# A change to a kernel

A Trainium2 kernel in raw Bass. Each change is traced through the code before it is run; then its result is given, and at the end why.

## The inputs

From the reference program:

~~~python
kernel_name = 'mk_decoder_preln_d2_seqx_r8_ce5e76'
~~~

The reference program's inputs, by name, type and shape:

~~~text
x: float32 [4, 256, 256]
ctx_512: float32 [4, 256, 64]
L0_attn_w_project: float32 [768, 256]
L0_attn_w_out: float32 [256, 256]
L0_xattn_W_k: float32 [64, 64]
L0_xattn_b_k: float32 [64]
L0_xattn_ln_gamma: float32 [256]
L0_xattn_ln_beta: float32 [256]
L0_ffn_w1: float32 [1024, 256]
L0_ffn_w2: float32 [1024, 256]
L0_ffn_w3: float32 [256, 1024]
L1_attn_Wq: float32 [256, 256]
L1_attn_Wk: float32 [256, 64]
L1_attn_Wv: float32 [256, 64]
L1_attn_Wproj: float32 [256, 256]
L1_xattn_Wq: float32 [2048, 256]
L1_xattn_w_kc_q: float32 [16, 128, 192]
L1_xattn_w_kc_kv: float32 [16, 128, 64]
L1_xattn_W_qr: float32 [16, 192, 64]
L1_xattn_W_kr: float32 [16, 64, 64]
L1_xattn_Wo: float32 [256, 2048]
L1_ffn_gate_w: float32 [32, 256]
L1_ffn_gate_bias: float32 [32]
L1_ffn_w1: float32 [32, 256, 128]
L1_ffn_w2: float32 [32, 128, 256]
L1_ffn_w3: float32 [32, 256, 128]
L1_ffn_shared_gate: float32 [256, 256]
L1_ffn_shared_up: float32 [256, 256]
L1_ffn_shared_down: float32 [256, 256]
~~~

## The kernel

This version passes the check below. Parts that the changes do not touch are left out, as marked.

~~~python
from contextlib import ExitStack
import concourse.bass as bass
from concourse import mybir
F32 = mybir.dt.float32
BF16 = mybir.dt.bfloat16
F32R = mybir.dt.float32r
U32 = mybir.dt.uint32
ALU = mybir.AluOpType
ACT = mybir.ActivationFunctionType
AX = mybir.AxisListType
P = 128
D = 256
NB = 4
SEQ = 256
KD = D // P
NT = NB * SEQ // P
NH = 16
HD = D // NH
# ... lines 19 to 26 left out
NE = 32
TOPK = 4
# ... lines 29 to 32 left out
CAP = 2 * (2 * 128 * TOPK // NE)
EC = 8
NC = NE // EC
SLOTS = EC * CAP
KS = SLOTS // P
STAGES = 6
class Steps:
    def __init__(self, eng, sem):
        self.eng, self.sem, self.done, self.shift = eng, sem, 0, 0
    def mark(self, ins):
        ins.then_inc(self.sem, 1)
        self.done += 1
    def wait(self):
        self.eng.wait_ge(self.sem, self.shift + self.done)
    def wait_apart(self, scrap):
        self.wait()
        self.eng.memset(scrap, 0.0)
    def loop(self, i, first, per):
        self.shift, self.done, self.first, self.per = i * per + first, 0, first, per
    def end(self, count, name):
        assert self.done == self.per, (name, "increments in an iteration:", self.done)
        self.shift, self.done = 0, self.first + count * self.per
# ... lines 55 to 62 left out
def build(nc, a, out):
    ctx = ExitStack()
    with ctx:
        def sb(name, shape, dt=F32):
            return ctx.enter_context(nc.sbuf_tensor(name, shape, dt))
# ... lines 68 to 74 stand in the diff
        X = sb("X", [P, NT, D])
        ident = sb("ident", [P, P])
        ident_h = sb("ident_h", [P, P], BF16)
        causal = sb("causal", [P, P])
        causal_h = sb("causal_h", [P, P], BF16)
        head_rows = sb("head_rows", [P, 8])
# ... lines 81 to 86 stand in the diff
        veps = sb("veps", [P, 2])
        rstd = sb("rstd", [P, 2])
        xns = sb("xns", [P, 2, 2, D])
        xn = xns[:, 0]
        xnTs = sb("xnTs", [P, 2, KD, SEQ])
        xnT = xnTs[:, 0]
        wqkv1 = sb("wqkv1", [P, KD, 384])
        wo1 = sb("wo1", [P, KD, D])
# ... lines 95 to 103 left out
        work = sb("work", [P, 14 * 512])
# ... lines 105 to 118 left out
        gamma = sb("gamma", [P, D])
        beta = sb("beta", [P, D])
        ctb = sb("ctb", [DC, SEQ])
        kvT = sb("kvT", [DC, SEQ])
        kvj = sb("kvj", [P, 2, DC])
        outT = sb("outT", [DC, SEQ])
# ... lines 125 to 131 stand in the diff
        s1 = w_ff[:, 0:2048].rearrange("p (k n) -> p k n", k=KD)
        s2 = w_ff[:, 2048:4096].rearrange("p (k n) -> p k n", k=KD)
        s3 = w_ff[:, 4096:6144].rearrange("p (k n) -> p k n", k=FF // P)
# ... lines 135 to 143 stand in the diff
        grcp = sb("grcp", [P, 2, 16])
        gscl = sb("gscl", [P, 2, 16])
        xq = xn
# ... lines 147 to 153 stand in the diff
        wo_x = raw[:, 8192:12288].rearrange("p (h n) -> p h n", h=NH)
        wqr = raw[0:64, 12288:15360].rearrange("p (h n) -> p h n", h=NH)
        wkr = raw[0:64, 15360:16384].rearrange("p (h n) -> p h n", h=NH)
# ... lines 157 to 160 left out
        kvr = at("kvr", [P, NT, 2, DC], 10240)
        kk = at("kk", [P, NB, 2, SEQ], 0, F32R)
        zz = at("zz", [P, 2, SEQ], 8192, F32R)
# ... lines 164 to 168 left out
        px = work[:, 3840:4864].rearrange("p (i r n) -> p i r n", i=2, r=2)
        pxT = work[:, 4864:5888].rearrange("p (i k n) -> p i k n", i=2, k=2)
# ... lines 171 to 179 stand in the diff
        su = sb("su", [P, KD, FS])
        sd = sb("sd", [P, KD, D])
        later = sb("later", [P, 128 + 32 + 64 + 16])
        before = later[:, 0:128]
# ... lines 184 to 194 stand in the diff
        gs = work[:, 1792:1824].rearrange("p (t g) -> p t g", t=NT)
        cmp_a = work[:, 1824:1952].rearrange("p (t g k) -> p t g k", t=NT, g=NG)
# ... lines 197 to 205 left out
        wrcp = work[:, 4040:4048]
        wgt = work[:, 4048:4304].rearrange("p (t e) -> p t e", t=NT)
        keep = work[:, 4304:4560].rearrange("p (t e) -> p t e", t=NT)
        posm = work[:, 4560:4816].rearrange("p (t e) -> p t e", t=NT)
# ... lines 210 to 220 left out
        setup = sem("setup")
# ... lines 222 to 225 left out
        xn_ready = sem("xn_ready")
        xnTp_ready = sem("xnTp_ready")
        xnT_ready = sem("xnT_ready")
        x_done = sem("x_done")
# ... lines 230 to 248 left out
        y_ready = sem("y_ready")
# ... lines 250 to 293 left out
        pxT_ready = sem("pxT_ready")
        cx_psum = sem("cx_psum")
# ... lines 296 to 316 stand in the diff
        ob_psum = sem("ob_psum")
        ob_ready = sem("ob_ready")
# ... lines 319 to 322 left out
        def _(sp):
            def load(dst, src, s):
                sp.dma_start(dst, src).then_inc(s, 16)
# ... lines 326 to 372 left out
            sp.wait_ge(x_done, NB * STAGES + (NC * NT // 2 if STAGES > 5 else 0))
            sp.dma_start(out.rearrange("(t p) d -> p t d", p=P), X[:]).then_inc(s_out, 16)
            sp.wait_ge(s_out, 16)
        @block.gpsimd
        def _(pool):
            pool.memset(ones[:], 1.0).then_inc(setup, 1)
# ... lines 379 to 385 stand in the diff
                                   ALU.add).then_inc(veps_s, 1)
                pool.wait_ge(veps_s, n + 1)
                pool.tensor_tensor(rstd[:], veps[:], halfneg[:], ALU.pow).then_inc(rstd_s, 1)
            def norm(n):
                rstd_of(n, 1e-5, mv_ready, veps_ready, rstd_ready)
            def attention(l):
                for u, b, j in slots():
                    v = u + 2
                    if 0 <= v < UNITS:
# ... lines 395 to 399 left out
                        for e in range(2):
                            pool.tensor_tensor(kM[:, v % 2, e, :], kT[:, (v // PAIRS) % 2, g, :],
                                               head_rows[:, 2 * pj + e:2 * pj + e + 1].to_broadcast([P, SEQ]),
                                               ALU.mult).then_inc(kM_ready[l], 1)
# ... lines 404 to 407 left out
            if STAGES > 1:
                pool.wait_ge(s_ctx, 7 * 16)
                with pool.Fori(0, NB) as b:
                    pool.tensor_copy(ctb[:].unsqueeze(1), ctxT[:, bass.ts(b, 1), :]).then_inc(ctb_ready, 1)
# ... lines 412 to 418 left out
            if STAGES > 4:
                norm(4 * NB)
                for u, b, h in cross_slots():
                    v = u + 1
                    if 0 <= v < CROSS:
# ... lines 424 to 426 left out
                        for f in range(2):
                            pool.tensor_tensor(qx_r[:, v % 2, f], qx_c[:, v % 2, f], qx_s[:, v % 2, 1 - f],
                                               ALU.add).then_inc(qx_ready, 1)
# ... lines 430 to 448 stand in the diff
            def copy_xnT(n):
                act.wait_ge(xnTp_ready, n + 1)
                act.activation(xnT[:], bank[:, 7, :].rearrange("p (k n) -> p k n", k=KD), ACT.Copy).then_inc(xnT_ready, 1)
            def attention(l):
# ... lines 453 to 466 left out
                shared = bank[:, 7, :].rearrange("p (k n) -> p k n", k=KD)
                for u, b, j in slots():
                    if 0 <= u + 1 < UNITS:
                        exps(u + 1)
                    if 0 <= u < UNITS:
# ... lines 472 to 474 left out
                        act.activation(probT[:, u % 2, 4:6, :], bank[:, 5, 0:256].rearrange("p (m n) -> p m n", m=2),
                                       ACT.Copy).then_inc(pT5_ready[l], 1)
# ... lines 477 to 504 left out
            if STAGES > 2:
# ... lines 506 to 512 left out
                with act.Fori(0, NB) as b:
                    copy_xnT(b + 2 * NB)
                    for r in range(2):
                        for c in range(2):
                            act.wait_ge(hid_psum, b * 4 + (2 * r + c + 1))
                            act.activation(gate_f[:, r, c * 512:(c + 1) * 512], bank[:, 2 * c, :], ACT.Silu,
                                           scale=wmean[:, 0:1]).then_inc(gate_ready, 1)
# ... lines 520 to 526 left out
            if STAGES > 4:
# ... lines 528 to 535 left out
                for g in range(PAIRS // 2):
                    act.wait_ge(fold_psum, NH + NH // 4 + g + 1)
                    act.activation(Cx[:, 2 * g:2 * g + 2], bank[:, g % 2, :].rearrange("p (j n) -> p j n", j=2),
                                   ACT.Copy).then_inc(fold_act, 1)
                act.wait_ge(kvrT_psum, 1)
                act.activation(kk[:, :, 0, :], bank[:, 5:7, :].rearrange("p a (b n) -> p (a b) n", b=2), ACT.Copy).then_inc(kk_lead, 1)
                copy_xnT(4 * NB)
                for u, b, h in cross_slots():
                    w = u - 4
                    if w >= 0 and w % 2 == 1:
                        j = w // 2
                        act.wait_ge(cT_psum, j + 1)
                        act.activation(cT[:, j % 2], bank[:, 2, 256:512], ACT.Copy).then_inc(cT_ready, 1)
# ... lines 549 to 557 left out
                    if 0 <= u < CROSS:
# ... lines 559 to 561 left out
                        act.activation(zz[:, u % 2], bank[:, 2, 0:SEQ], ACT.Copy).then_inc(z_ready, 1)
                    if 0 <= w < CROSS:
# ... lines 564 to 566 left out
                        act.activation(pxT[:, w % 2], bank[:, 5, :].rearrange("p (k n) -> p k n", k=2), ACT.Copy).then_inc(pxT_ready, 1)
                    if h == 8 and 0 <= b < NB - 1:
                        act.wait_ge(xnTp_ready, 4 * NB + b + 2)
# ... lines 570 to 598 stand in the diff
            dve.tensor_copy(ident_h[:], ident[:]).then_inc(casts, 1)
            dve.tensor_copy(causal_h[:], causal[:]).then_inc(casts, 1)
            dve.wait_ge(s_x, 16)
            def norm(n, b, st):
                for r in range(2):
                    st.mark(dve.bn_stats(stat[:, r, :], X[:, bass.ts(b, 2), :][:, r, :]))
                st.wait_apart(scrap[:])
                for r in range(2):
                    dve.bn_aggr(mv[:, r, :], stat[:, r, :]).then_inc(mv_ready, 1)
                dve.wait_ge(mv_ready, 2 * n + 2)
                dve.wait_ge(rstd_ready, n + 1)
                for r in range(2):
                    dve.tensor_scalar(xn[:, r, :], X[:, bass.ts(b, 2), :][:, r, :], mv[:, r, 0:1], rstd[:, r:r + 1],
                                      ALU.subtract, ALU.mult).then_inc(xn_ready, 1)
            def add_y(n, b, col, scale=None):
                dve.wait_ge(y_ready, n + 1)
                xb = X[:, bass.ts(b, 2), :]
                y = col.rearrange("p (r n) -> p r n", r=2)
                if scale is None:
                    dve.tensor_tensor(xb, y, xb, ALU.add).then_inc(x_done, 1)
                else:
                    dve.scalar_tensor_tensor(xb, y, scale, xb, ALU.mult, ALU.add).then_inc(x_done, 1)
            def attention(l, st):
                def row_max(u):
                    i = u % 2
                    for r in range(2):
                        dve.wait_ge(s_ready[l], 2 * u + r + 1)
                        n = SEQ if r else P
                        dve.tensor_reduce(nmax[:, i, 2 * r:2 * r + 2],
                                          bank[:, 2 * i + r, 0:2 * n].rearrange("p (e n) -> p e n", e=2),
                                          AX.X, ALU.max, negate=True).then_inc(max_ready[l], 1)
# ... lines 630 to 642 left out
                def rope(n, r):
                    dve.wait_ge(proj[1], 4 * n + r + 1)
                    src = bank[:, 7, 0:320].rearrange("p (h n) -> p h n", n=HD)
# ... lines 646 to 690 left out
            if STAGES > 1:
                st = Steps(dve, dve_steps[1])
                with dve.Fori(0, NB) as b:
# ... lines 694 to 719 left out
                    for r in range(2):
                        xb = X[:, bass.ts(b, 2), :][:, r, :]
# ... lines 722 to 780 left out
            if STAGES > 3:
                dve.wait_ge(s_w1, 4 * 16)
                dve.wait_ge(x_done, 3 * NB)
                attention(1, Steps(dve, dve_steps[3]))
            if STAGES > 4:
                dve.wait_ge(s_wx, 10 * 16)
                st = Steps(dve, dve_steps[4])
                src = ctxk[:].rearrange("p (b r) n -> p b r n", b=NB)
                dve.tensor_tensor(kv_c, src, cosk[:].unsqueeze(1).to_broadcast([P, NB, 2, DC]), ALU.mult).then_inc(kv_parts, 1)
                for f in range(2):
                    o = DC // 2 * f
                    dve.tensor_tensor(kv_s[:, :, :, o:o + 32], src[:, :, :, 32 - o:64 - o],
                                      sink[:, :, o:o + 32].unsqueeze(1).to_broadcast([P, NB, 2, 32]), ALU.mult).then_inc(kv_parts, 1)
                dve.wait_ge(kv_parts, 3)
                for e in range(2):
                    dve.tensor_tensor(kvr[:, :, e, :], kv_c.rearrange("p b r n -> p (b r) n"),
                                      kv_s.rearrange("p b r n -> p (b r) n"), ALU.add).then_inc(kvr_ready, 1)
                def cross_stats(b):
                    for r in range(2):
                        st.mark(dve.bn_stats(stat[:, r, :], X[:, 2 * b + r, :]))
                    st.wait()
                    for r in range(2):
                        dve.bn_aggr(mv[:, r, :], stat[:, r, :]).then_inc(mv_ready, 1)
                def cross_apply(b):
                    dve.wait_ge(mv_ready, 2 * (4 * NB + b) + 2)
                    dve.wait_ge(rstd_ready, 4 * NB + b + 1)
# ... lines 807 to 812 stand in the diff
                dve.wait_ge(kk_lead, 1)
                dve.tensor_tensor(kk[:, :, 1, :], bank[:, 5:7, :].rearrange("p a (b n) -> p (a b) n", b=2),
                                  kk[:, :, 0, :].bitcast(F32), ALU.subtract).then_inc(kk_ready, 1)
                for u, b, h in cross_slots():
                    w = u - 1
                    if 0 <= w < CROSS:
                        dve.wait_ge(sx_ready, w + 1)
                        dve.tensor_reduce(nmax[:, w % 2, 0:2], bank[:, 3 + w % 2, :].rearrange("p (r n) -> p r n", r=2),
                                          AX.X, ALU.max, negate=True).then_inc(mx_ready, 1)
                    w = u + 1
                    if w < CROSS:
# ... lines 824 to 827 left out
                        dve.tensor_tensor(qx_c[:, w % 2], q, cosq[:], ALU.mult).then_inc(qx_cs, 1)
                        dve.tensor_tensor(qx_s[:, w % 2], q, sinq[:], ALU.mult).then_inc(qx_cs, 1)
                    if 0 <= u < CROSS:
                        dve.wait_ge(z_ready, u + 1)
                        dve.tensor_tensor(zz[DC:P, u % 2], bank[DC:P, 2, 0:SEQ], zz[DC:P, u % 2].bitcast(F32),
                                          ALU.subtract).then_inc(z_split, 1)
                    w = u - 2
                    if 0 <= w < CROSS:
# ... lines 836 to 841 left out
                        st.wait()
                        dve.tensor_tensor(cn[:, j % 2, :, e * DC:(e + 1) * DC],
                                          bank[:, 6, 0:256].rearrange("p (r n) -> p r n", r=2)[:, :, e * DC:(e + 1) * DC],
                                          rsum[:, :, k:k + 1].to_broadcast([P, 2, DC]), ALU.mult).then_inc(cn_ready, 1)
                    if 0 <= b < NB - 1:
                        if h == 4:
# ... lines 848 to 871 stand in the diff
                step(dve.tensor_tensor(scb, sc, gbias[:].unsqueeze(1).to_broadcast([P, NT, NE]), ALU.add))
# ... lines 873 to 878 stand in the diff
                own = gs.unsqueeze(3).to_broadcast([P, NT, NG, NG])
                st.mark(dve.tensor_tensor(cmp_a, other, own, ALU.is_gt))
                step(dve.tensor_tensor(cmp_b, other, own, ALU.is_equal))
                step(dve.tensor_tensor(cmp_b, cmp_b, earlier.rearrange("p (g k) -> p g k", g=NG).unsqueeze(1).to_broadcast(
                    [P, NT, NG, NG]), ALU.mult))
                step(dve.tensor_tensor(cmp_a, cmp_a, cmp_b, ALU.add))
                step(dve.tensor_reduce(rank, cmp_a.rearrange("p t g k -> p (t g) k"), AX.X, ALU.add))
                step(dve.tensor_scalar(rank, rank, 2.0, None, ALU.is_lt))
# ... lines 887 to 898 stand in the diff
                                              idx_f[:, t, 0:TOPK].unsqueeze(1).to_broadcast([P, NE, TOPK]), ALU.is_equal))
# ... lines 900 to 905 stand in the diff
                    if t < NT - 1:
                        step(dve.tensor_tensor(seen[:, t], seen[:, t - 1], mask[:, t - 1], ALU.add))
                    else:
                        dve.tensor_tensor(seen[:, t], seen[:, t - 1], mask[:, t - 1], ALU.add).then_inc(mask_ready, 1)
                step(dve.tensor_tensor(wgt, sc, mask, ALU.mult))
                step(dve.tensor_reduce(wsum, wgt, AX.X, ALU.add))
# ... lines 912 to 941 stand in the diff
            mm, tr = pe.matmul, pe.transpose
            pe.wait_ge(s_const, 3 * 16)
            pe.wait_ge(casts, 2)
            def turn_xn(n, ready=None, count=None, then=None):
                pe.wait_ge(xn_ready if ready is None else ready, 2 * n + 2 if ready is None else count)
                for k in range(KD):
                    for r in range(2):
                        o = tr(bank[:, 7, k * SEQ + r * P:k * SEQ + (r + 1) * P], xn[:, r, k * P:(k + 1) * P], ident[:])
                o.then_inc(xnTp_ready, 1)
                if then:
                    then()
                pe.wait_ge(xnT_ready, n + 1)
            def attention(l):
                def score(u):
# ... lines 956 to 962 left out
                    for r in range(2):
# ... lines 964 to 967 left out
                        mm(view[:, :, n - P:n], ident_h[:], causal_h[:].unsqueeze(1).to_broadcast([P, 2, P]),
                           start=False, stop=True, skip_group_check=True).then_inc(s_ready[l], 1)
# ... lines 970 to 1067 left out
            if STAGES > 1:
                pe.wait_ge(s_ctx, 7 * 16)
                with pe.Fori(0, NB) as b:
                    pe.wait_ge(ctb_ready, b + 1)
                    for r in range(2):
                        mm(bank[:, 1, r * DC:(r + 1) * DC], ctb[:, r * P:(r + 1) * P], wk[:], start=True, stop=True,
                           skip_group_check=True)
                    mm(bank[0:DC, 0, 0:SEQ], wk[:], ctb[:], start=True, stop=True).then_inc(kv_psum, 1)
                    turn_xn(b + NB)
                    pe.wait_ge(kvj_ready, b + 1)
                    for k in range(2):
                        o = mm(bank[0:DC, 2, 0:SEQ], kvj[:, k, :], xnT[:, k, :], start=(k == 0), stop=(k == 1))
# ... lines 1080 to 1082 left out
                    for r in range(2):
                        o = mm(bank[:, 3, r * SEQ:(r + 1) * SEQ], outT[:, r * P:(r + 1) * P], kvT[:], start=True, stop=True,
# ... lines 1085 to 1091 stand in the diff
                with pe.Fori(0, NB) as b:
                    turn_xn(b + 2 * NB, xq_ready, b + 1)
                    def hidden(r):
                        for c in range(2):
                            if r == 1:
                                pe.wait_ge(hid_used, b * 4 + (c + 1))
                            for w, src in enumerate((s1, s2)):
# ... lines 1099 to 1115 left out
                    o.then_inc(y_ready, 1)
# ... lines 1117 to 1119 left out
            if STAGES > 4:
# ... lines 1121 to 1148 left out
                for u, b, h in cross_slots():
# ... lines 1150 to 1195 left out
                    if w >= 0 and w % 2 == 1:
# ... lines 1197 to 1203 left out
                        if j % PAIRS == PAIRS - 1:
                            o.then_inc(y_ready, 1)
# ... lines 1206 to 1224 left out
                    if h == 8 and 0 <= b < NB - 1:
                        pe.wait_ge(xn_ready, 2 * (4 * NB + b + 1) + 2)
                        pe.wait_ge(qx_cs, 2 * (u + 1))
                        for k in range(KD):
                            for r in range(2):
                                o = tr(bank[:, u % 2, k * SEQ + r * P:k * SEQ + (r + 1) * P],
                                       xns[:, (b + 1) % 2, r, k * P:(k + 1) * P], ident[:])
# ... lines 1232 to 1279 stand in the diff
                        for e in range(EC):
                            for k in range(KD):
                                o = mm(bank[:, 4 + w, e * CAP:(e + 1) * CAP],
# ... lines 1283 to 1304 stand in the diff
           L1_xattn_w_kc_q, L1_xattn_w_kc_kv, L1_xattn_W_qr, L1_xattn_W_kr, L1_xattn_Wo, L1_ffn_gate_w,
           L1_ffn_gate_bias, L1_ffn_w1, L1_ffn_w2, L1_ffn_w3, L1_ffn_shared_gate, L1_ffn_shared_up, L1_ffn_shared_down):
# ... lines 1307 to 1324 left out
        np.broadcast_to(np.arange(NE, dtype=f), (P, NE)),
        np.broadcast_to(np.arange(CAP, dtype=f), (P, CAP)),
# ... lines 1327 to 1337 left out
    def rows(w, k):
# ... lines 1339 to 1363 left out
~~~

## The check

Each version is built for the chip and then run in the instruction-level simulator with its race detector on. The run must end, and the outputs must be finite and agree with the reference within bounds. A version can fail by a data race, a semaphore race, a deadlock, NaN or inf, wrong values, a read of memory that it has not written, or a refusal by the build. The simulator fills memory that was never written with NaN and refuses most reads of bytes that still belong to an earlier tile.

## Change 1, to the kernel above

~~~diff
--- before.py
+++ after.py
@@ -68,7 +68,7 @@
         def sem(name):
             return ctx.enter_context(nc.semaphore(name))
         room = (nc.sbuf_base + 31) // 32 * 32
-        sb("shared_room", [P, 4096])
+        sb("shared_room", [P, 4096 + 8])
         def at(name, shape, start, dt=F32):
             return nc.alloc_sbuf_tensor_at(name, shape, dt, offset=room + start)
         bank = ctx.enter_context(nc.psum_tensor("bank", [P, 8, 512], F32))
@@ -81,6 +81,7 @@
         ones = sb("ones", [P, P])
         halfneg = sb("halfneg", [P, 2])
         epsilons = sb("epsilons", [P, 4])
+        many_halves = sb("many_halves", [P, 2, NT])
         scrap = sb("scrap", [P, 1])
         stat = sb("stat", [P, 2, 6])
         mv = sb("mv", [P, 2, 2])
@@ -125,7 +126,9 @@
         simn = work[:, 0:512].rearrange("p (r n) -> p r n", r=2)
         simg = work[:, 512:1024].rearrange("p (r n) -> p r n", r=2)
         prob_x = work[:, 1024:1536].rearrange("p (r n) -> p r n", r=2)
-        early = sb("early", [P, 2 * EC * 768])
+        early_at = (nc.sbuf_base + 31) // 32 * 32 - room
+        early = at("early", [P, 2 * EC * 768], early_at)
+        sb("early_room", [P, 2 * EC * 768 + 8])
         wqkv0 = early[:, 0:1536].rearrange("p (k n) -> p k n", k=KD)
         wo0 = early[:, 1536:2048].rearrange("p (k n) -> p k n", k=KD)
         w_ff = early[:, 2048:2048 + 6144]
@@ -135,9 +138,9 @@
         Aq = early[:, 0:6144].rearrange("p (h k n) -> p h k n", h=NH, k=KD)
         Gq = early[0:HC, 6144:10240].rearrange("p (m e n) -> p m e n", m=2 * NH, e=2)
         Cx = early[:, 10240:12288].rearrange("p (j n) -> p j n", j=PAIRS)
-        hot = early[:, 0:4096].rearrange("p (t n) -> p t n", t=NT)
-        hotw = early[:, 4096:8192].rearrange("p (t n) -> p t n", t=NT)
-        hotT = early[:, 8192:12288].rearrange("p (t k n) -> p t k n", t=NT, k=KS)
+        hot = [at(f"hot{i}", [P, NT, SLOTS], early_at + i * NT * SLOTS * 4, F32R) for i in range(2)]
+        hotT = at("hotT", [P, NT, KS, P], early_at + 2 * NT * SLOTS * 4, F32R)
+        xm = early[:, 8192:8192 + NT * D].rearrange("p (t n) -> p t n", t=NT)
         wabs = sb("wabs", [P, 3])
         wmean = sb("wmean", [P, 3])
         gmax = sb("gmax", [P, 2, 16])
@@ -147,7 +150,9 @@
         gate_f = work[:, 0:2048].rearrange("p (r n) -> p r n", r=2)
         hid = work[:, 2048:4096].rearrange("p (r n) -> p r n", r=2)
         hidT = work[:, 4096:6144].rearrange("p (r m n) -> p r m n", r=2, m=8)
-        raw = sb("raw", [P, 16384])
+        raw_at = (nc.sbuf_base + 31) // 32 * 32 - room
+        raw = at("raw", [P, 16384], raw_at)
+        sb("raw_room", [P, 16384 + 8])
         wq_x = raw[:, 0:4096].rearrange("p (h n) -> p h n", h=NH)
         wcq = raw[:, 4096:7168].rearrange("p (h n) -> p h n", h=NH)
         wckv = raw[:, 7168:8192].rearrange("p (h n) -> p h n", h=NH)
@@ -171,9 +176,14 @@
         cn = work[:, 5888:6400].rearrange("p (i r n) -> p i r n", i=2, r=2)
         cT = work[:, 6400:6912].rearrange("p (i n) -> p i n", i=2)
         ew = raw[:, 0:12288].rearrange("p (i w n) -> p i w n", i=2, w=3)
-        XN = raw[:, 12288:14336].rearrange("p (t n) -> p t n", t=NT)
-        bufT = raw[:, 14336:15360].rearrange("p (k n) -> p k n", k=KD)
-        ob = raw[:, 15360:16384].rearrange("p (k n) -> p k n", k=KS)
+        XN = [at(f"XN{i}", [P, NT, D], raw_at + (12288 + i * NT * D) * 4, F32R) for i in range(2)]
+        ob = [at(f"ob{i}", [P, KS, D], i * KS * D * 4, F32R) for i in range(2)]
+        xmT = at("xmT", [P, NB, KD, SEQ], 2 * KS * D * 4)
+        wslot = sb("wslot", [P, KS])
+        mstat = sb("mstat", [P, NT, 6])
+        mmv = sb("mmv", [P, NT, 2])
+        mveps = sb("mveps", [P, NT])
+        mrstd = sb("mrstd", [P, NT])
         gw = sb("gw", [P, KD, NE])
         gbias = sb("gbias", [P, NE])
         sg = sb("sg", [P, KD, FS])
@@ -184,11 +194,11 @@
         iota_e = later[:, 128:160]
         iota_s = later[:, 160:224]
         earlier = later[:, 224:240]
-        sh_g = work[:, 0:512].rearrange("p (f n) -> p f n", f=2)
-        sh_h = work[:, 512:1024].rearrange("p (f n) -> p f n", f=2)
+        sh_g = work[:, 4816:5840].rearrange("p (i f n) -> p i f n", i=2, f=2)
+        sh_h = work[:, 5840:6864].rearrange("p (i f n) -> p i f n", i=2, f=2)
+        bufT = work[:, 4816:5840].rearrange("p (k n) -> p k n", k=KD)
         h_g = work[:, 0:512]
         h_T = work[:, 512:1024]
-        lg = sb("lg", [P, NT, NE])
         sc = work[:, 1024:1280].rearrange("p (t e) -> p t e", t=NT)
         scb = work[:, 1280:1536].rearrange("p (t e) -> p t e", t=NT)
         top_g = work[:, 1536:1792].rearrange("p (g n) -> p g n", g=NT * NG)
@@ -296,21 +306,32 @@
         cn_ready = sem("cn_ready")
         cT_psum = sem("cT_psum")
         cT_ready = sem("cT_ready")
-        xn_kept = sem("xn_kept")
+        mmv_ready = sem("mmv_ready")
+        mveps_ready = sem("mveps_ready")
+        mrstd_ready = sem("mrstd_ready")
+        xm_ready = sem("xm_ready")
+        xmT_psum = sem("xmT_psum")
+        xmT_ready = sem("xmT_ready")
+        XN_lead = sem("XN_lead")
+        XN_trail = sem("XN_trail")
         lg_psum = sem("lg_psum")
-        lg_ready = sem("lg_ready")
         sh_psum = sem("sh_psum")
+        shy_psum = sem("shy_psum")
+        weights_ready = sem("weights_ready")
+        ws_psum = sem("ws_psum")
+        ws_ready = sem("ws_ready")
+        ob_lead = sem("ob_lead")
+        hotT_even = sem("hotT_even")
+        hotT_odd = sem("hotT_odd")
         shg_ready = sem("shg_ready")
         shh_ready = sem("shh_ready")
         esig_ready = sem("esig_ready")
         mask_ready = sem("mask_ready")
         pos_psum = sem("pos_psum")
         hot_ready = sem("hot_ready")
-        hotw_ready = sem("hotw_ready")
         gat_psum = sem("gat_psum")
         buf_ready = sem("buf_ready")
         hotT_psum = sem("hotT_psum")
-        hotT_ready = sem("hotT_ready")
         eh_psum = sem("eh_psum")
         eg_ready = sem("eg_ready")
         eh_ready = sem("eh_ready")
@@ -379,7 +400,9 @@
             pool.memset(halfneg[:], -0.5).then_inc(setup, 1)
             pool.memset(epsilons[:, 0:2], 1e-5).then_inc(setup, 1)
             pool.memset(epsilons[:, 2:4], 1e-6).then_inc(setup, 1)
-            pool.wait_ge(setup, 4)
+            pool.memset(many_halves[:, 0], -0.5).then_inc(setup, 1)
+            pool.memset(many_halves[:, 1], 1e-5).then_inc(setup, 1)
+            pool.wait_ge(setup, 6)
             def rstd_of(n, eps, mv_s, veps_s, rstd_s):
                 pool.wait_ge(mv_s, 2 * (n + 1))
                 pool.tensor_tensor(veps[:], mv[:, :, 1], epsilons[:, 0:2] if eps == 1e-5 else epsilons[:, 2:4],
@@ -430,19 +453,16 @@
                     if h == 4 and 0 <= b < NB - 1:
                         norm(4 * NB + b + 1)
             if STAGES > 5:
-                with pool.Fori(0, NB) as b:
-                    norm(b + 5 * NB)
-                    pool.wait_ge(xn_ready, b * 2 + (10 * NB + 2))
-                    pool.tensor_copy(XN[:, bass.ts(b, 2), :], xn[:]).then_inc(xn_kept, 1)
-                for c in range(NC):
-                    for t in range(NT):
-                        pool.wait_ge(hot_ready, NT * c + t + 1)
-                        if c > 0:
-                            pool.wait_ge(hotT_psum, NT * (c - 1) + t + 1)
-                        pool.tensor_tensor(hotw[:, t].rearrange("p (e n) -> p e n", e=EC),
-                                           hot[:, t].rearrange("p (e n) -> p e n", e=EC),
-                                           wgt[:, t, c * EC:(c + 1) * EC].unsqueeze(2).to_broadcast([P, EC, CAP]),
-                                           ALU.mult).then_inc(hotw_ready, 1)
+                pool.wait_ge(mmv_ready, NT)
+                pool.tensor_tensor(mveps[:], mmv[:, :, 1], many_halves[:, 1], ALU.add).then_inc(mveps_ready, 1)
+                pool.wait_ge(mveps_ready, 1)
+                pool.tensor_tensor(mrstd[:], mveps[:], many_halves[:, 0], ALU.pow).then_inc(mrstd_ready, 1)
+                for b in range(NB):
+                    pool.wait_ge(xm_ready, 2 * b + 2)
+                    pool.wait_ge(XN_lead, b + 1)
+                    ts = slice(2 * b, 2 * b + 2)
+                    pool.tensor_tensor(XN[1][:, ts, :], xm[:, ts, :], XN[0][:, ts, :].bitcast(F32),
+                                       ALU.subtract).then_inc(XN_trail, 1)
         @block.scalar
         def _(act):
             act.preload_act_table(ACT.Exp)
@@ -570,29 +590,35 @@
                         act.activation(xnTs[:, (b + 1) % 2], bank[:, u % 2, :].rearrange("p (k n) -> p k n", k=KD),
                                        ACT.Copy).then_inc(xnT_ready, 1)
             if STAGES > 5:
+                for b in range(NB):
+                    ts = slice(2 * b, 2 * b + 2)
+                    act.wait_ge(xmT_psum, b + 1)
+                    act.activation(xmT[:, b], bank[:, 6 + b % 2, :].rearrange("p (k n) -> p k n", k=KD), ACT.Copy).then_inc(xmT_ready, 1)
+                    act.activation(XN[0][:, ts, :], xm[:, ts, :], ACT.Copy).then_inc(XN_lead, 1)
+                act.wait_ge(lg_psum, 1)
+                act.activation(scb, bank[:, 0, 0:NT * NE].rearrange("p (t e) -> p t e", t=NT), ACT.Exp, scale=-1.0).then_inc(esig_ready, 1)
                 act.preload_act_table(ACT.Silu)
-                with act.Fori(0, NB) as b:
-                    copy_xnT(b + 5 * NB)
-                    act.wait_ge(lg_psum, b + 1)
-                    act.activation(lg[:, bass.ts(b, 2), :], bank[:, 0, 0:2 * NE].rearrange("p (r e) -> p r e", r=2),
-                                   ACT.Copy).then_inc(lg_ready, 1)
+                for b in range(NB):
                     act.wait_ge(sh_psum, b + 1)
-                    act.activation(sh_g, bank[:, 1, :].rearrange("p (f n) -> p f n", f=2), ACT.Silu).then_inc(shg_ready, 1)
-                act.preload_act_table(ACT.Exp)
-                act.wait_ge(lg_ready, NB)
-                act.activation(scb, lg[:], ACT.Exp, scale=-1.0).then_inc(esig_ready, 1)
-                act.preload_act_table(ACT.Silu)
+                    if b >= 2:
+                        act.wait_ge(shh_ready, b - 1)
+                    act.activation(sh_g[:, b % 2], bank[:, 1 + 2 * (b % 2), :].rearrange("p (f n) -> p f n", f=2), ACT.Silu).then_inc(shg_ready, 1)
+                act.wait_ge(gat_psum, 1)
+                act.activation(bufT, bank[:, 0:2, :], ACT.Copy).then_inc(buf_ready, 1)
                 for c in range(NC):
-                    act.wait_ge(gat_psum, c + 1)
-                    act.activation(bufT, bank[:, 0:2, :], ACT.Copy).then_inc(buf_ready, 1)
-                    for t in range(NT):
-                        act.wait_ge(hotT_psum, NT * c + t + 1)
-                        act.activation(hotT[:, t], bank[:, 2 + t % 2, :].rearrange("p (k n) -> p k n", k=KS),
-                                       ACT.Copy).then_inc(hotT_ready, 1)
                     act.wait_ge(eh_psum, c + 1)
                     act.activation(h_g, bank[:, 4, :], ACT.Silu).then_inc(eg_ready, 1)
+                    for t in range(0, NT, 2):
+                        act.wait_ge(hotT_psum, NT * c + t + 1)
+                        act.activation(hotT[:, t], bank[:, 2, :].rearrange("p (k n) -> p k n", k=KS), ACT.Copy).then_inc(hotT_even, 1)
                     act.wait_ge(ob_psum, c + 1)
-                    act.activation(ob, bank[:, 6:8, :].rearrange("p a (k n) -> p (a k) n", k=2), ACT.Copy).then_inc(ob_ready, 1)
+                    act.wait_ge(ws_ready, 2 * (c + 1))
+                    for s in range(KS):
+                        act.activation(ob[0][:, s, :], bank[:, 6 + s // 2, (s % 2) * D:(s % 2 + 1) * D], ACT.Copy,
+                                       scale=wslot[:, s:s + 1]).then_inc(ob_lead, 1)
+                    if c + 1 < NC:
+                        act.wait_ge(gat_psum, c + 2)
+                        act.activation(bufT, bank[:, 0:2, :], ACT.Copy).then_inc(buf_ready, 1)
         @block.vector
         def _(dve):
             dve.wait_ge(s_const, 3 * 16)
@@ -807,6 +833,13 @@
                     for r in range(2):
                         dve.tensor_scalar(xns[:, b % 2, r, :], X[:, 2 * b + r, :], mv[:, r, 0:1], rstd[:, r:r + 1],
                                           ALU.subtract, ALU.mult).then_inc(xn_ready, 1)
+                def expert_stats(tiles):
+                    dve.wait_ge(x_done, 4 * NB + tiles[-1] // 2 + 1)
+                    for t in tiles:
+                        st.mark(dve.bn_stats(mstat[:, t, :], X[:, t, :]))
+                    st.wait()
+                    for t in tiles:
+                        dve.bn_aggr(mmv[:, t, :], mstat[:, t, :]).then_inc(mmv_ready, 1)
                 dve.wait_ge(x_done, 4 * NB)
                 cross_stats(0)
                 cross_apply(0)
@@ -848,24 +881,32 @@
                             cross_stats(b + 1)
                         if h == 6:
                             cross_apply(b + 1)
+                    if STAGES > 5 and b == NB and h == 0:
+                        expert_stats(range(0, NT - 2))
                     if b >= 1 and h == 3:
                         dve.wait_ge(y_ready, 3 * NB + b)
                         xb = X[:, 2 * b - 2:2 * b, :]
                         dve.tensor_tensor(xb, bank[:, 7, :].rearrange("p (r n) -> p r n", r=2), xb, ALU.add).then_inc(x_done, 1)
             if STAGES > 5:
                 dve.wait_ge(s_wm, 6 * 16)
+                expert_stats(range(NT - 2, NT))
                 st = Steps(dve, dve_steps[5])
-                with dve.Fori(0, NB) as b:
-                    st.loop(b, 0, 2)
-                    dve.wait_ge(x_done, b + (4 * NB + 1))
-                    norm(b + 5 * NB, b, st)
-                    dve.wait_ge(shg_ready, b + 1)
-                    dve.tensor_tensor(sh_h, bank[:, 2, :].rearrange("p (f n) -> p f n", f=2), sh_g, ALU.mult).then_inc(shh_ready, 1)
-                    add_y(b + 4 * NB, b, bank[:, 3, :])
-                st.end(NB, "shared expert")
+                dve.wait_ge(mmv_ready, NT)
+                dve.wait_ge(mrstd_ready, 1)
+                for t in range(NT):
+                    dve.tensor_scalar(xm[:, t, :], X[:, t, :], mmv[:, t, 0:1], mrstd[:, t:t + 1], ALU.subtract,
+                                      ALU.mult).then_inc(xm_ready, 1)
                 def step(ins):
                     st.mark(ins)
                     st.wait()
+                def shared_hidden(b):
+                    dve.wait_ge(shg_ready, b + 1)
+                    dve.tensor_tensor(sh_h[:, b % 2], bank[:, 2 + 3 * (b % 2), :].rearrange("p (f n) -> p f n", f=2),
+                                      sh_g[:, b % 2], ALU.mult).then_inc(shh_ready, 1)
+                def shared_add(b):
+                    dve.wait_ge(shy_psum, b + 1)
+                    dve.tensor_tensor(X[:, 2 * b:2 * b + 2, :], bank[:, 6 + b % 2, :].rearrange("p (r n) -> p r n", r=2),
+                                      X[:, 2 * b:2 * b + 2, :], ALU.add).then_inc(x_done, 1)
                 dve.wait_ge(esig_ready, 1)
                 step(dve.tensor_scalar_add(scb, scb, 1.0))
                 step(dve.reciprocal(sc, scb))
@@ -873,6 +914,7 @@
                 for g in range(NT * NG):
                     st.mark(dve.max(top_g[:, g, :], scb[:, g // NG, EG * (g % NG):EG * (g % NG + 1)]))
                 st.wait()
+                shared_hidden(0)
                 step(dve.tensor_tensor(gs, top_g.rearrange("p (t g) n -> p t g n", t=NT)[:, :, :, 0],
                                        top_g.rearrange("p (t g) n -> p t g n", t=NT)[:, :, :, 1], ALU.add))
                 other = gs.unsqueeze(2).to_broadcast([P, NT, NG, NG])
@@ -887,12 +929,15 @@
                 step(dve.tensor_tensor(tmp_e.rearrange("p t (g n) -> p (t g) n", g=NG),
                                        scb.rearrange("p t (g n) -> p (t g) n", g=NG),
                                        rank.unsqueeze(2).to_broadcast([P, NT * NG, EG]), ALU.mult))
+                shared_hidden(1)
                 for t in range(NT):
                     st.mark(dve.max(top_e[:, t, :], tmp_e[:, t, :]))
                 st.wait()
                 for t in range(NT):
                     st.mark(dve.max_index(idx_u[:, t, :], top_e[:, t, :], tmp_e[:, t, :]))
                 st.wait()
+                shared_add(0)
+                shared_hidden(2)
                 step(dve.tensor_copy(idx_f, idx_u[:]))
                 for t in range(NT):
                     st.mark(dve.tensor_tensor(pick[:, t], iota_e.unsqueeze(2).to_broadcast([P, NE, TOPK]),
@@ -900,6 +945,8 @@
                 st.wait()
                 st.mark(dve.tensor_reduce(mask, pick, AX.X, ALU.add))
                 st.wait()
+                shared_add(1)
+                shared_hidden(3)
                 st.mark(dve.memset(seen[:, 0], 0.0))
                 st.wait()
                 for t in range(1, NT):
@@ -912,30 +959,54 @@
                 step(dve.tensor_scalar_add(wsum, wsum, 1e-20))
                 step(dve.reciprocal(wrcp, wsum))
                 step(dve.tensor_scalar_mul(wrcp, wrcp, 2.0))
-                step(dve.tensor_tensor(wgt, wgt, wrcp.unsqueeze(2).to_broadcast([P, NT, NE]), ALU.mult))
+                dve.tensor_tensor(wgt, wgt, wrcp.unsqueeze(2).to_broadcast([P, NT, NE]), ALU.mult).then_inc(weights_ready, 1)
                 dve.wait_ge(pos_psum, 1)
                 pos = bank[:, 4, 0:NT * NE].rearrange("p (t e) -> p t e", t=NT)
                 step(dve.scalar_tensor_tensor(keep, pos, float(CAP), mask, ALU.is_lt, ALU.mult))
                 step(dve.scalar_tensor_tensor(posm, pos, 1.0, keep, ALU.add, ALU.mult))
                 step(dve.tensor_scalar_add(posm, posm, -1.0))
+                shared_add(2)
+                shared_add(3)
+                def one_hot(c, t):
+                    if c >= 2:
+                        dve.wait_ge(hotT_psum, NT * (c - 2) + t + 1)
+                    dve.tensor_tensor(hot[c % 2][:, t].rearrange("p (e n) -> p e n", e=EC),
+                                      iota_s.unsqueeze(1).to_broadcast([P, EC, CAP]),
+                                      posm[:, t, c * EC:(c + 1) * EC].unsqueeze(2).to_broadcast([P, EC, CAP]),
+                                      ALU.is_equal).then_inc(hot_ready, 1)
+                for t in range(NT):
+                    one_hot(0, t)
                 for c in range(NC):
-                    for t in range(NT):
-                        if c > 0:
-                            dve.wait_ge(hotw_ready, NT * (c - 1) + t + 1)
-                        if c > 0 and t == 0:
-                            dve.wait_ge(gat_psum, c)
-                        dve.tensor_tensor(hot[:, t].rearrange("p (e n) -> p e n", e=EC),
-                                          iota_s.unsqueeze(1).to_broadcast([P, EC, CAP]),
-                                          posm[:, t, c * EC:(c + 1) * EC].unsqueeze(2).to_broadcast([P, EC, CAP]),
-                                          ALU.is_equal).then_inc(hot_ready, 1)
+                    if c == 0:
+                        for t in range(NT):
+                            one_hot(1, t)
+                    dve.wait_ge(ws_psum, c + 1)
+                    for e in range(2):
+                        rows = slice(CAP * e, CAP * (e + 1))
+                        ws = bank[rows, 2, 0:KS * EC].rearrange("p (s n) -> p s n", s=KS)
+                        for s in range(KS):
+                            o = dve.tensor_copy(wslot[rows, s:s + 1], ws[:, s, 2 * s + e:2 * s + e + 1])
+                        o.then_inc(ws_ready, 1)
                     dve.wait_ge(eg_ready, c + 1)
                     dve.tensor_tensor(h_T, bank[:, 5, :], h_g, ALU.mult).then_inc(eh_ready, 1)
+                    for t in range(1, NT, 2):
+                        dve.wait_ge(hotT_psum, NT * c + t + 1)
+                        dve.tensor_copy(hotT[:, t], bank[:, 3, :].rearrange("p (k n) -> p k n", k=KS)).then_inc(hotT_odd, 1)
+                    dve.wait_ge(ws_ready, 2 * (c + 1))
+                    for s in range(KS):
+                        dve.wait_ge(ob_lead, KS * c + s + 1)
+                        dve.scalar_tensor_tensor(ob[1][:, s, :], bank[:, 6 + s // 2, (s % 2) * D:(s % 2 + 1) * D],
+                                                 wslot[:, s:s + 1], ob[0][:, s, :].bitcast(F32), ALU.mult,
+                                                 ALU.subtract).then_inc(ob_ready, 1)
                     for q in range(NT // 2):
                         n = c * (NT // 2) + q
+                        if c + 2 < NC:
+                            one_hot(c + 2, 2 * q)
+                            one_hot(c + 2, 2 * q + 1)
                         dve.wait_ge(ey_psum, n + 1)
                         xb = X[:, 2 * q:2 * q + 2, :]
                         dve.wait_ge(x_done, 6 * NB + max(0, n - 3))
-                        dve.tensor_tensor(xb, bank[:, 0 + n % 2, :].rearrange("p (r n) -> p r n", r=2), xb,
+                        dve.tensor_tensor(xb, bank[:, 6 + n % 2, :].rearrange("p (r n) -> p r n", r=2), xb,
                                           ALU.add).then_inc(x_done, 1)
         @block.tensor
         def _(pe):
@@ -1085,7 +1156,7 @@
                                skip_group_check=True)
                     o.then_inc(sim_ready, 1)
             if STAGES > 2:
-                pe.wait_ge(setup, 4)
+                pe.wait_ge(setup, 6)
                 pe.wait_ge(wabs_ready, 3)
                 mm(bank[:, 6, 0:3], ones[:], wabs[:], start=True, stop=True).then_inc(wmean_psum, 1)
                 pe.wait_ge(sign_ready, 4)
@@ -1232,48 +1303,89 @@
                         o.then_inc(xnTp_ready, 1)
             if STAGES > 5:
                 pe.wait_ge(s_wm, 6 * 16)
-                with pe.Fori(0, NB) as b:
-                    turn_xn(b + 5 * NB)
-                    for r in range(2):
+                def turn_xm(b):
+                    pe.wait_ge(xm_ready, 2 * b + 2)
+                    if b >= 2:
+                        pe.wait_ge(xmT_ready, b - 1)
+                    for k in range(KD):
+                        for r in range(2):
+                            o = tr(bank[:, 6 + b % 2, k * SEQ + r * P:k * SEQ + (r + 1) * P],
+                                   xm[:, 2 * b + r, k * P:(k + 1) * P], ident[:])
+                    o.then_inc(xmT_psum, 1)
+                def logits(b):
+                    pe.wait_ge(xmT_ready, b + 1)
+                    for r in range(2):
+                        t = 2 * b + r
                         for k in range(KD):
-                            o = mm(bank[:, 0, r * NE:(r + 1) * NE], xnT[:, k, r * P:(r + 1) * P], gw[:, k, :],
+                            o = mm(bank[:, 0, t * NE:(t + 1) * NE], xmT[:, b, k, r * P:(r + 1) * P], gw[:, k, :],
                                    start=(k == 0), stop=(k == KD - 1), skip_group_check=True)
-                    o.then_inc(lg_psum, 1)
+                    if b == NB - 1:
+                        o.then_inc(lg_psum, 1)
+                def shared_in(b):
+                    if b >= 2:
+                        pe.wait_ge(shg_ready, b - 1)
+                        pe.wait_ge(shh_ready, b - 1)
                     for w, src in enumerate((sg, su)):
                         for f in range(2):
                             for k in range(KD):
-                                o = mm(bank[:, 1 + w, f * SEQ:(f + 1) * SEQ], src[:, k, f * P:(f + 1) * P], xnT[:, k, :],
+                                o = mm(bank[:, (1, 2, 3, 5)[2 * (b % 2) + w], f * SEQ:(f + 1) * SEQ],
+                                       src[:, k, f * P:(f + 1) * P], xmT[:, b, k, :],
                                        start=(k == 0), stop=(k == KD - 1), skip_group_check=True)
                     o.then_inc(sh_psum, 1)
+                def shared_out(b):
                     pe.wait_ge(shh_ready, b + 1)
+                    if b >= 2:
+                        pe.wait_ge(x_done, 5 * NB + b - 1)
                     for r in range(2):
                         for f in range(2):
-                            o = mm(bank[:, 3, r * D:(r + 1) * D], sh_h[:, f, r * P:(r + 1) * P], sd[:, f, :],
+                            o = mm(bank[:, 6 + b % 2, r * D:(r + 1) * D], sh_h[:, b % 2, f, r * P:(r + 1) * P], sd[:, f, :],
                                    start=(f == 0), stop=(f == 1), skip_group_check=True)
-                    o.then_inc(y_ready, 1)
+                    o.then_inc(shy_psum, 1)
+                turn_xm(0)
+                for b in range(NB):
+                    if b + 1 < NB:
+                        turn_xm(b + 1)
+                    logits(b)
+                shared_in(0)
+                shared_in(1)
+                pe.wait_ge(xmT_ready, NB)
+                shared_out(0)
+                shared_in(2)
+                shared_out(1)
+                shared_in(3)
                 pe.wait_ge(mask_ready, 1)
                 mm(bank[:, 4, 0:NT * NE], before, mask.rearrange("p t e -> p (t e)"), start=True, stop=False)
                 mm(bank[:, 4, 0:NT * NE], ones[:], seen.rearrange("p t e -> p (t e)"), start=False,
                    stop=True).then_inc(pos_psum, 1)
+                shared_out(2)
+                shared_out(3)
+                def gather(c, k):
+                    if k == 0:
+                        if c > 0:
+                            pe.wait_ge(buf_ready, c)
+                        else:
+                            pe.wait_ge(XN_lead, NB)
+                            pe.wait_ge(XN_trail, NB)
+                            pe.wait_ge(esig_ready, 1)
+                    for t in range(NT):
+                        pe.wait_ge(hot_ready, NT * c + t + 1)
+                        for part in range(2):
+                            o = mm(bank[:, k, :], XN[part][:, t, k * P:(k + 1) * P], hot[c % 2][:, t, :],
+                                   start=(t == 0 and part == 0), stop=(t == NT - 1 and part == 1))
+                    if k == KD - 1:
+                        o.then_inc(gat_psum, 1)
+                for k in range(KD):
+                    gather(0, k)
                 for c in range(NC):
                     i = c % 2
+                    pe.wait_ge(weights_ready, 1)
                     if c > 0:
-                        pe.wait_ge(x_done, 6 * NB + 4 * c)
-                    else:
-                        pe.wait_ge(xn_kept, NB)
-                    for t in range(NT):
-                        pe.wait_ge(hot_ready, NT * c + t + 1)
-                        for k in range(KD):
-                            o = mm(bank[:, k, :], XN[:, t, k * P:(k + 1) * P], hot[:, t, :], start=(t == 0), stop=(t == NT - 1))
-                    o.then_inc(gat_psum, 1)
-                    for t in range(NT):
-                        n = NT * c + t
-                        pe.wait_ge(hotw_ready, n + 1)
-                        if n >= 2:
-                            pe.wait_ge(hotT_ready, n - 1)
-                        for k in range(KS):
-                            o = tr(bank[:, 2 + t % 2, k * P:(k + 1) * P], hotw[:, t, k * P:(k + 1) * P], ident[:])
-                        o.then_inc(hotT_psum, 1)
+                        pe.wait_ge(hotT_even, NT // 2 * c)
+                    for s in range(KS):
+                        for t in range(NT):
+                            o = mm(bank[:, 2, s * EC:(s + 1) * EC], hot[i][:, t, s * P:(s + 1) * P].bitcast(F32),
+                                   wgt[:, t, c * EC:(c + 1) * EC], start=(t == 0), stop=(t == NT - 1), skip_group_check=True)
+                    o.then_inc(ws_psum, 1)
                     pe.wait_ge(buf_ready, c + 1)
                     pe.wait_ge(experts_in[i], 16 * 3 * (c // 2 + 1))
                     for w in range(2):
@@ -1283,22 +1395,41 @@
                                        ew[:, i, w, (KD * e + k) * FE:(KD * e + k + 1) * FE], bufT[:, k, e * CAP:(e + 1) * CAP],
                                        start=(k == 0), stop=(k == KD - 1), skip_group_check=True)
                     o.then_inc(eh_psum, 1)
+                    for t in range(NT):
+                        if t == 0:
+                            pe.wait_ge(ws_ready, 2 * (c + 1))
+                        elif t >= 2 and t % 2 == 0:
+                            pe.wait_ge(hotT_even, NT // 2 * c + t // 2)
+                        elif t >= 3:
+                            pe.wait_ge(hotT_odd, NT // 2 * c + t // 2)
+                        elif c > 0:
+                            pe.wait_ge(hotT_odd, NT // 2 * c)
+                        for k in range(KS):
+                            o = tr(bank[:, 2 + t % 2, k * P:(k + 1) * P], hot[i][:, t, k * P:(k + 1) * P].bitcast(F32), ident[:])
+                        o.then_inc(hotT_psum, 1)
+                    if c + 1 < NC:
+                        gather(c + 1, 0)
                     pe.wait_ge(eh_ready, c + 1)
+                    pe.wait_ge(x_done, 6 * NB + c * (NT // 2))
                     for e in range(EC):
                         s, half = e // 2, CAP * (e % 2)
                         o = mm(bank[half:half + CAP, 6 + s // 2, (s % 2) * D:(s % 2 + 1) * D], h_T[:, e * CAP:(e + 1) * CAP],
                                ew[:, i, 2, e * D:(e + 1) * D], start=True, stop=True, skip_group_check=True)
                     o.then_inc(ob_psum, 1)
-                    pe.wait_ge(ob_ready, c + 1)
-                    pe.wait_ge(hotT_ready, NT * (c + 1))
+                    if c + 1 < NC:
+                        gather(c + 1, 1)
+                    pe.wait_ge(ob_ready, KS * (c + 1))
+                    pe.wait_ge(hotT_even, NT // 2 * (c + 1))
+                    pe.wait_ge(hotT_odd, NT // 2 * (c + 1))
                     for q in range(NT // 2):
                         n = c * (NT // 2) + q
                         if q >= 2:
                             pe.wait_ge(x_done, 6 * NB + n - 1)
                         for r in range(2):
                             for s in range(KS):
-                                o = mm(bank[:, n % 2, r * D:(r + 1) * D], hotT[:, 2 * q + r, s, :], ob[:, s, :],
-                                       start=(s == 0), stop=(s == KS - 1), skip_group_check=True)
+                                for part in range(2):
+                                    o = mm(bank[:, 6 + n % 2, r * D:(r + 1) * D], hotT[:, 2 * q + r, s, :], ob[part][:, s, :],
+                                           start=(s == 0 and part == 0), stop=(s == KS - 1 and part == 1), skip_group_check=True)
                         o.then_inc(ey_psum, 1)
 def kernel(x, ctx_512, L0_attn_w_project, L0_attn_w_out, L0_xattn_W_k, L0_xattn_b_k, L0_xattn_ln_gamma, L0_xattn_ln_beta,
            L0_ffn_w1, L0_ffn_w2, L0_ffn_w3, L1_attn_Wq, L1_attn_Wk, L1_attn_Wv, L1_attn_Wproj, L1_xattn_Wq,
~~~

### Trace

1. The diff, hunk by hunk.
- `shared_room` grows by 8 floats. `many_halves` is added.
- `early` and `raw` become `at(...)` tensors, each with a padded room allocated behind it.
- `hot` becomes two F32R buffers, `hotT` becomes F32R, and `xm` is laid in `early`.
- `XN` becomes an F32R pair in `raw`. `ob` (a pair) and `xmT` go into the shared room. Small tiles `wslot`, `mstat`, `mmv`, `mveps`, `mrstd` are added.
- `sh_g`, `sh_h`, `bufT` move to `work` 4816..6864. `lg` goes.
- Fifteen semaphores are added and four removed.
- Pool: `setup` now reaches 6. The stage-6 norm and `hotw` are replaced by one rstd for all tiles plus the `XN[1]` residue.
- Act: `xmT`, `XN[0]`, exp of the logits, four Silu, even `hotT`, `ob[0]` scaled by `wslot`.
- DVE: `expert_stats`, `xm`, `shared_hidden`, `shared_add`, one-hots a chunk ahead, `wslot`, odd `hotT`, `ob[1]`.
- PE: `turn_xm`, `logits`, `shared_in`, `shared_out`, `gather`, slot weights; expert results move to banks 6 and 7.

2. Layout in bytes, with CAP=64, SLOTS=512, KS=4, NT=8.
- `early` is 49152 bytes: `hot0` 0..16384, `hot1` 16384..32768, `hotT` 32768..49152. That is an exact fit.
- The rooms start at most 31 bytes before the rounded address, and 8 floats is 32 bytes, so each room covers its tensor.
- `raw` is 65536: XN0 at 49152, XN1 at 57344, end 65536.
- Shared room: `ob` 0..8192, `xmT` 8192..16384, and 4096 floats is 16384.
- New tiles and pads add about 500 bytes while `lg` frees 1024, so space shrinks.

3. Does `xm` (`early` floats 8192..10240) survive under `hotT` tiles 0..3? `hotT` is written after `hotT_psum`. The PE reaches that only past `pe.wait_ge(XN_lead, NB)` and `pe.wait_ge(XN_trail, NB)` in `gather(0, 0)`, and those cover the Act and Pool reads. The PE's own transposes of `xm` come before them. The old `Gq` contents were read by the PE ahead of the cross results, whose `x_done` 20 precedes `xm`. No overlap in time.

4. Statistics. At `b == NB and h == 0`, `expert_stats(range(0, 6))` waits `x_done` 16+2+1=19. The add at b=3, h=3 covers tiles 4 and 5 and makes the 19th, earlier on the DVE. After the loop tiles 6, 7 wait for 20, made at b=4, h=3. `st` is still the stage-5 object, because it is rebound on the next line. `mmv_ready` ends at 8 = NT. Pool adds 1e-5, waits, takes the power; DVE waits `mrstd_ready`. Every byte is written before it is read.

5. Transposes and logits. The PE runs turn 0, turn 1, logits 0, turn 2 (`xmT_ready` 1), logits 1, turn 3 (`xmT_ready` 2), logits 2 and 3. Act bumps `xmT_ready` before `XN_lead`. Act reads `xm` after `xmT_psum`, which follows the PE's `xm_ready` wait, so that read is ordered. Bank 0 receives eight groups of 32 columns one after another. `lg_psum` is raised at b=3. A later start clears only bits of finished groups.

6. Shared expert, can it lock up? DVE order is hidden 0, hidden 1, add 0, hidden 2, add 1, hidden 3, mask, pos, add 2, add 3. PE order is in 0, in 1, out 0 (shh 1), in 2 (shg 1, shh 1), out 1 (shh 2), in 3, pos (mask), out 2 (shh 3, `x_done` 21), out 3 (shh 4, 22). Act's Silu 2 waits shh 1 and Silu 3 waits shh 2. Each wait is met by something already passed. Banks are 1/2 for even b and 3/5 for odd b, and Act and DVE read those same numbers. `sh_h[0]` is rewritten after DVE waited `shy_psum` 1, so PE's read is over. `x_done` ends at 24.

7. `bufT` shares bytes with `sh_g`. Act copies into it after `gat_psum` 1. The gather needs `hot_ready`, raised by DVE after `shared_add(3)`, hence after every `sh_g` read. Bank 0 waits for `esig_ready`. Bank 1 was read for b=2, and `shh` 3 was waited on in out 2. Whether anything in the omitted `work` lines above 4816 is live then cannot be seen.

8. Slot weights. The PE computes `hot`ᵀ·`wgt` into bank 2, 32 columns. Partition p of slot tile s belongs to expert 2s + p//64, and DVE copies `ws[:, s, 2*s+e]` for rows 64e.., which is right. `weights_ready` guards `wgt`. Only the fourth copy carries `then_inc`; the Trainium skill's PSUM page calls the VectorE queue strict FIFO, and the same engine's last instruction carries the increment, though it does not state completion order outright. `wslot` for c+1 is written after DVE waited `ob_lead` 4(c+1), so Act is done reading.

9. `hotT` for c=0: t=0 waits `ws_ready` 2; t=1 needs bank 3, free since shh 4; t=2 even 1; t=3 odd 1; t=6 even 3; t=7 odd 3. For c=1: even 4 before the weights, t=1 odd 4, t=2 even 5, t=3 odd 5. Act writes bank 2's tiles and DVE bank 3's. The branches are right.

10. Chunk loop order. PE: weights, eh, transposes, gather(c+1, 0), ob, gather(c+1, 1), ey. `one_hot(1, *)` precedes DVE's first `ws_psum` wait. `one_hot(c+2, 2 * q)` and `one_hot(c+2, 2 * q + 1)` precede the `ey_psum` wait of the same q, and each waits `hotT_psum` 8c+t+1, after the gather and weight reads of that buffer. Act's bufT copy c+1 waits `gat_psum` c+2, after eh c on the PE. ob waits `x_done` 24+4c, supplied by DVE's previous chunk. ey at q=2, c=0 waits 25, which is add 0 (bank 6); c=3, n=15 waits 38, which is add 13 (bank 7). The final total is 24+16=40, which the output wait asks for. No cycle.

11. `ob`: Act reads bank 6 for s=0 and raises `ob_lead`; DVE then reads s=0 while Act may read s=1 in the same bank. Is that a fault? Both are reads, so no data is disordered. The PSUM page says two engines on one bank and quadrant collide on silicon, reads against reads included, so this would matter there. The check names races and bank conflicts; whether its detector counts read with read is not printed. It remains the open risk. The PE's later writes wait `ob_ready` 4(c+1), which covers DVE and through `ob_lead` Act.

12. Numbers and operands. XN0+XN1 and ob0+ob1 restore near-fp32 precision, and `hot` holds 0 and 1. Weighting the output rows equals weighting the scatter. The F32R matmuls have F32R on both sides, and the transposes bitcast to F32. `ob[1]` has one PSUM input. Pool touches SBUF only. Act scale by a `[P,1]` operand is already used with Silu.

13. Left-out lines: the sync loads of `ew` are not printed and decide nothing here.

14. Weighing: every printed wait matches its increments, lifetimes close, and the arithmetic is preserved. The riskiest new access is DVE's read of bank 6/7 beside Act's; `dve.wait_ge(ob_lead, KS * c + s + 1)` orders the data but not the bank. If it fails, a bank conflict is likeliest. The forecast is a pass.

Verdict before the run: it passes the check (chance of passing: 66 in 100).

### Result

The version failed with a data race.

~~~text
PsumBankConflict: PSUM bank conflict (core 0): DVE READ(bank) and the earlier Activation READ(bank) both use PSUM bank 6, partitions 0-31, and nothing orders them: the earlier instruction is Activation instruction #746 and engine DVE is only synchronized with Activation instructions through #745.
Prior Instruction I-2269 : ACT Activation out=[dt.float32r@ob0_64_set+256:[[1024, 128], [1, 256]]] in=[dt.float32@bank_set+3328:[[4096, 128], [1, 256]], 0, dt.float32@wslot_set+1:[[4, 128], [1, 1]], 0] func=ActivationFunctionType.Copy  update:S[ob_lead]++1
Current Instruction I-4318 : DVE TensorScalarPtr wait:S[ob_lead]>=1 out=[dt.float32r@ob1_65_set:[[1024, 128], [1, 256]]] in=[dt.float32@bank_set+3072:[[4096, 128], [1, 256]], dt.float32@wslot_set:[[4, 128], [1, 1]], dt.float32@ob0_64_set:[[1024, 128], [1, 256]]] op0=AluOpType.mult reverse0=False op1=AluOpType.subtract reverse1=False apply_transpose=False is_tensor_scalar_addr=False is_scalar_tensor_tensor=True is_tensor_tensor_scan=False negate_second_output=False  update:S[ob_ready]++1
~~~

## Trying a fix

Step 11 found this. Activation #746 is the s=1 read of bank 6; DVE's s=0 read waits only for `ob_lead` 1, covering #745. DVE needs both Activation reads of a bank first: counts 2, 2, 4, 4 per chunk, also curing bank 7.

~~~diff
--- before.py
+++ after.py
@@ -995,5 +995,5 @@
                     dve.wait_ge(ws_ready, 2 * (c + 1))
                     for s in range(KS):
-                        dve.wait_ge(ob_lead, KS * c + s + 1)
+                        dve.wait_ge(ob_lead, KS * c + 2 * (s // 2) + 2)
                         dve.scalar_tensor_tensor(ob[1][:, s, :], bank[:, 6 + s // 2, (s % 2) * D:(s % 2 + 1) * D],
                                                  wslot[:, s:s + 1], ob[0][:, s, :].bitcast(F32), ALU.mult,
~~~

DVE enters bank 6 after both Activation reads there, and bank 7 after all four, in every chunk. Activation never waits for `ob_ready` between its four reads, so no cycle arises, and the totals stay. The main remaining risk is a hidden fault: a left-out load that counts `ob_ready`, now four per chunk, or a later chunk's overlap. The printed waits close, which favours a pass. Chance of passing: 77 in 100.

The patched version passed the check.

The run confirms that waiting for both scalar-engine copies of a bank closes the conflict, and that no hidden fault follows in the simulator; the patched version was not run on a chip. The patch cures the fault. It gives up the overlap of two engines inside one bank, and keeps that between banks 6 and 7. The forecast's left-out load counting `ob_ready` was a guess.

## Why change 1 failed

The deciding rule is the Trainium skill's PSUM page's: two engines may not use one bank and quadrant at once, reads against reads included. Before the change one scalar-engine copy took `bank[:, 6:8, :]` whole into `ob`, and the vector engine read neither bank in the chunk loop. A chip would be harmed where the reads overlap: the page measured `PSUM_COLLISION` (status 1004) and wrong data for ScalarE against VectorE reads.

The trace in hindsight. Step 11 found the pair and cited the rule, but wrote "Both are reads, so no data is disordered", which does not hold on a chip, where colliding reads return wrong data, and left open whether the detector counts read against read. Its sentence that the check names bank conflicts is false: the check as printed names a data race and no bank conflict, and the run reported this conflict as a data race. Writing out the first trip was enough: the wait is 1, the copy for s=1 is not covered, and 6 + 0 // 2 equals 6 + 1 // 2. Step 14 even named `dve.wait_ge(ob_lead, KS * c + s + 1)` as ordering the data but not the bank, yet forecast a pass.

Step 8 gives the slot row as expert 2s + p//64, which matches the `wslot` copies. Step 10's "No cycle" stands, since the patched version differs only in that wait and ran to its end.

To carry over. When two engines take turns on tiles that share a PSUM bank, compute the bank and the 32-partition quadrants of each access. Where both are shared, every access of the other engine must be ordered before or after this one, even when both only read; a wait that covers only the copy of the same tile is not enough if another copy from that bank can still run.
